# A change to a kernel

A Trainium2 kernel in raw Bass. Each change is traced through the code before it is run; then its result is given, and at the end why.

## The inputs

From the reference program:

~~~python
kernel_name = 'mk_decoder_postln_d2_seqx_r4_a55b09'
~~~

The reference program's inputs, by name, type and shape:

~~~text
x: float32 [4, 1024, 256]
ctx_1024: float32 [4, 77, 256]
L0_attn_rel_pos: float32 [1]
L0_attn_Wq: float32 [256, 256]
L0_attn_Wk: float32 [256, 256]
L0_attn_Wv: float32 [256, 256]
L0_attn_Wo: float32 [256, 256]
L0_xattn_W_out: float32 [256, 256]
L0_xattn_b_out: float32 [256]
L0_ffn_router_w: float32 [256, 64]
L0_ffn_router_b: float32 [64]
L0_ffn_w1: float32 [64, 256, 64]
L0_ffn_b1: float32 [64, 64]
L0_ffn_w2: float32 [64, 64, 256]
L0_ffn_b2: float32 [64, 256]
L0_ffn_sw1: float32 [2, 256, 512]
L0_ffn_sb1: float32 [2, 512]
L0_ffn_sw2: float32 [2, 512, 256]
L0_ffn_sb2: float32 [2, 256]
L1_attn_w_q: float32 [64, 256]
L1_attn_w_k: float32 [64, 256]
L1_attn_w_v: float32 [64, 256]
L1_attn_w_o: float32 [256, 64]
L1_attn_gate: float32 [1]
L1_attn_memory: float32 [64, 64]
L1_attn_memory_norm: float32 [64]
L1_xattn_W_q: float32 [256, 256]
L1_xattn_W_k: float32 [256, 256]
L1_xattn_W_v: float32 [256, 256]
L1_xattn_W_o: float32 [256, 256]
L1_xattn_b_o: float32 [256]
L1_ffn_router_w: float32 [8, 256]
L1_ffn_w_gate: float32 [8, 512, 256]
L1_ffn_w_up: float32 [8, 512, 256]
L1_ffn_w_down: float32 [8, 256, 512]
~~~

## The kernel

This version passes the check below. Parts that the changes do not touch are left out, as marked.

~~~python
from contextlib import ExitStack
import numpy as np
import concourse.bass as bass
from concourse import mybir
F32 = mybir.dt.float32
ALU = mybir.AluOpType
ACT = mybir.ActivationFunctionType
AX = mybir.AxisListType
P = 128
NB, SEQ, DM = 4, 1024, 256
NT = NB * SEQ
KC = DM // P
CTX = 77
XH, XD = 16, 16
# ... lines 15 to 17 left out
MEM = 64
STEPS = SEQ // P
LN_EPS = 1e-5
CLIP = 1e-6
# ... lines 22 to 38 left out
        for job, ring in jobs:
# ... lines 40 to 46 left out
class Shared:
    def __init__(self, nc, sems):
# ... lines 49 to 52 left out
        self.turned, self.ready = take(nc, sems, "turned"), take(nc, sems, "ready")
class Count:
    def __init__(self, sem):
        self.sem, self.n = sem, 0
# ... lines 57 to 131 left out
    for job in order:
# ... lines 133 to 144 left out
    for job in order:
        out.append(job)
        if job in behind:
# ... lines 148 to 161 left out
SEQUENCE1 = [
# ... lines 163 to 165 left out
    ("pv", 3, 3), ("q", 2, 1), ("x0t", 0, 0), ("x0t", 0, 1), ("mx", 2, 0), ("wout", 3, 0), ("mx", 2, 1), ("lqk", 0, 0),
    ("up", 1, 0), ("sig", 0, 0), ("mx", 2, 2), ("lv", 0, 0), ("ct", 1, 0), ("tri", 0, 0), ("tri", 0, 1), ("mx", 2, 3),
    ("wout", 3, 1),
]
def attention_phase(nc, sems, shared, layer, d, src, src_t, dst, dst_t, experts, prefetch, lists, slots, weights, page_ends,
                    spare=None, route=None, block=None,
                    over=(), kept=(), late_on_pool=None, late_on_vector=None, units=None):
    first = layer == 0
    order = with_units(steady(SEQUENCE0)) if first else with_late(steady(SEQUENCE1))
    prep_jobs = [] if first else [(("key", b, 0), "narrow") for b in range(NB)]
    plan = Banks(prep_jobs + bank_jobs(order), {"wide": ["w"], "narrow": [0, 1, 2, 3]}, shared.uses)
    score_scale = 1.0 if first else float(XD) ** -0.5
    E = experts
    R, K = (R0, K0) if first else (R1, K1)
    TS = NB * P
    with ExitStack() as ctx:
        def sb(name, shape, dt=F32):
            return ctx.enter_context(nc.sbuf_tensor(f"{name}_{layer}", shape, dt))
        def sem(name):
            return take(nc, sems, f"{name}_{layer}")
# ... lines 186 to 188 left out
        ident = sb("ident", [P, P])
        head_mask = sb("head_mask", [P, P // XD])
        mask2 = sb("mask2", [P, 2])
        sel_at = sb("sel_at", [P, 4])
        sel = sb("sel", [P, 4, CTX])
        causal = sb("causal", [P, P])
        keys = sb("keys", [P, NB, KC, 2 * CTX])
        vals = sb("vals", [CTX, NB, XH, 2 * XD])
        wout = sb("wout", [P, KC, DM])
        bout = sb("bout", [P, DM])
        router = sb("router", [P, KC, E])
# ... lines 200 to 216 left out
        ctx_t = pt[:, 0, 0:NB * KC * CTX].rearrange("p (b c k) -> p b c k", b=NB, c=KC)
# ... lines 218 to 225 left out
        before = sb("before", [P, P])
        ones_sq = sb("ones_sq", [P, P])
        ones_row = sb("ones_row", [P, E])
        pages_i = sb("pages_i", [P, 2, 2, E], mybir.dt.int32)
        pages = sb("pages", [P, 2, E])
        base = sb("base", [P, E])
# ... lines 232 to 236 left out
        counts = sb("counts", [P, NB + 1, E])
        place = sb("place", [P, NB, E])
        slot = sb("slot", [P, NB, K])
        if first:
            xt = units.sw2[:].rearrange("p (k c n) m -> p k c (n m)", k=2, c=KC)
            wqk = sb("wqk", [P, KC, 2 * DM])
            wv = sb("wv", [P, KC, DM])
            wo = sb("wo", [P, KC, DM])
            scale_qk = sb("scale_qk", [P, 4, P])
            decay_s = sb("decay_s", [P, 2])
            block_mask = sb("block_mask", [P, P])
            state_mask = sb("state_mask", [P, 2, 4, RD])
            router_b = sb("router_b", [P, E])
            b2 = sb("b2", [E, DM])
            sb2 = sb("sb2", [P, 2, DM])
            qk = units.sw1[:].rearrange("p c (a n) -> p (c a) n", a=2)
            v, kr = (units.sx[:, k].rearrange("p c (b n) -> p (c b) n", b=2) for k in range(2))
# ... lines 254 to 260 stand in the diff
            x2s = sb("x2s", [P, NB, DM])
            rest = sb("rest", [P, NB, E])
            turned, ratio = sb2[:].rearrange("p a n -> p (a n)"), rest[:].rearrange("p b e -> p (b e)")
            cw = sb("cw", [P, NB, E])
            cwt = sb("cwt", [E, TS])
            qt = x1t
        else:
            xt, qt = (units.sw2[:].rearrange("p (k c n) m -> p k c (n m)", k=2, c=KC)[:, k] for k in range(2))
            wlin = sb("wlin", [P, KC, 3, MEM])
            wo = sb("wo", [P, DM])
            wq = sb("wq", [P, KC, DM])
            wk = sb("wk", [P, KC, DM])
            wv = sb("wv", [P, KC, DM])
            memory = sb("memory", [P, MEM + 1])
            mem_norm = sb("mem_norm", [P, MEM])
            gate = sb("gate", [P, 1])
            mixw = sb("mixw", [P, 2])
            small = sb("small", [P, 4])
            iota = sb("iota", [P, E])
# ... lines 280 to 282 left out
            sigk = sb("sigk", [P, NB, MEM])
            v = sb("v", [P, NB, MEM + 1])
            tri = sb("tri", [P, 2, 2, P])
            state = sb("state", [P, 2, 2 * (MEM + 1)])
            den = sb("den", [P, 2, 3, 4])
            part = sb("part", [P, 2, 2, 2, MEM])
            comb = sb("comb", [P, NB, MEM])
            combt = sb("combt", [P, 2 * P])
            x2 = units.sw1[:].rearrange("p k (b n) -> p k b n", b=NB)
            top_u = sb("top_u", [P, NB, 8], mybir.dt.uint32)
            top_i = sb("top_i", [P, NB * K1])
            hot = sb("hot", [P, NB, K1, E])
# ... lines 295 to 300 stand in the diff
        xt_in = [sem(f"xt_in{k}") for k in range(2)] if first else None
        mv_done = [sem("mv1_done"), sem("mv2_done")]
        rstd = [sem("rstd1"), sem("rstd2")]
        x1_done = sem("x1_done")
        att_done = sem("att_done")
# ... lines 306 to 319 left out
        else:
            gate_exp = sem("gate_exp")
            sig_done = sem("sig_done")
            comb_done = sem("comb_done")
        def filled(eng, job):
            k, use = plan.place[job]
            eng.wait_ge(full[k], use + 1)
            return psum[k]
        def emptied(eng, job):
            k, use = plan.place[job]
            eng.wait_ge(free[k], use + 1)
        def empties(ins, job):
            ins.then_inc(free[plan.place[job][0]], 1)
        def col(t):
            return t.rearrange("(c p) n -> p c n", p=P)
        def blanks(i):
            most = [(NB * P * K0 * (n + 1) // R0 + E - 1) // CLEAR + 1 for n in range(STEPS)]
            return range(most[i - 1] if i else 0, most[i])
        def clearing(n):
# ... lines 339 to 363 stand in the diff
            for of_before, count in over:
                eng.wait_ge(of_before, count)
        @block.sync
        def _(sp):
# ... lines 368 to 373 left out
            def load_t(i):
                span = slice(i * P, (i + 1) * P)
                if first:
                    for b in range(NB):
# ... lines 378 to 385 stand in the diff
            load_t(1)
            prefetch(sp, 0)
            if first:
                sp.wait_ge(pool_ready, 3)
            out_rows = dst.rearrange("(b s) n -> s b n", b=NB)
            for n in range(STEPS + 3 if first else 0):
                for k, at in clearing(n):
                    sp.dma_start(lists[at * CLEAR * R0:(at + 1) * CLEAR * R0, :].rearrange("(p t) n -> p t n", p=P),
                                 zero[:].unsqueeze(1).broadcast_to([P, CLEAR * R0 // P, DM])).then_inc(blank[k], 16)
# ... lines 395 to 400 left out
                if 0 < n and n + 1 < STEPS:
                    filled(sp, ("x1t", n - 1, 0))
                    filled(sp, ("x1t", n - 1, 1))
# ... lines 404 to 412 left out
                if n + 2 < STEPS:
                    filled(sp, ("v", n, 1))
                    filled(sp, ("qk", n, 3))
                    load_t(n + 2)
                if n == STEPS - 1:
                    filled(sp, ("v", n, 1))
                    filled(sp, ("qk", n, 3))
                    sp.dma_start(units.sw2[:], d["sw2"].rearrange("e (c p) n -> p (e c) n", p=P)).then_inc(units.sw2_in, 16)
                    filled(sp, ("up", n, 0))
# ... lines 422 to 432 left out
            for n in range(0 if first else STEPS + 3):
# ... lines 434 to 438 left out
                if 2 <= n < STEPS:
                    filled(sp, ("x1t", n - 2, 0))
                    filled(sp, ("x1t", n - 2, 1))
# ... lines 442 to 453 left out
        def _(pool):
            step = Step(pool, shared.pool_step)
            def norm_scale(which, i):
                var, mean = mv[:, which, :, 1], mv[:, which, :, 0]
                pool.wait_ge(mv_done[which], 2 * (i + 1))
                step(nc.gpsimd.tensor_tensor(rs[:, which, 0], var, eps[:], ALU.add))
                nc.gpsimd.tensor_tensor(rs[:, which, 2], mean, minus[:], ALU.mult)
                step(nc.gpsimd.tensor_tensor(rs[:, which, 1], rs[:, which, 0], half[:], ALU.pow))
                nc.gpsimd.tensor_tensor(rs[:, which, 3], rs[:, which, 2], rs[:, which, 1], ALU.mult)\
# ... lines 463 to 467 left out
            nc.gpsimd.memset(half[:], -0.5)
            nc.gpsimd.memset(minus[:], -1.0)
            nc.gpsimd.memset(eps[:], LN_EPS).then_inc(pool_ready, 1)
            nc.gpsimd.memset(peak[:], 0.0).then_inc(pool_ready, 1)
# ... lines 472 to 478 stand in the diff
                    pool.wait_ge(pool_ready, POOL_READY - 1 + n)
            for stage, i, part_no in order:
                if stage == "late":
                    late_on_pool(pool, i)
                if stage == "ln1":
                    norm_scale(0, i)
                if stage == "ln1" and not first:
                    pool.wait_ge(x1_done, NB * (i + 1))
                    if i >= ahead:
                        emptied(pool, ("wout", i - ahead, 1))
                    nc.gpsimd.tensor_tensor(x1b[:, i % ahead], x[:, i % 2], bout[:].unsqueeze(1).broadcast_to([P, NB, DM]), ALU.add)\
# ... lines 490 to 511 left out
                                in_=x2[:, i % 2, b, :], in_offset=None).then_inc(scattered[i % 2], 16)
            if first:
                pool.wait_ge(blank[STEPS - 1], 16 * len(blanks(STEPS - 1)))
        @block.scalar
        def _(act):
# ... lines 517 to 524 stand in the diff
                pair = slice(2 * p, 2 * p + 2)
                if stage == "unit":
                    units.activate(nc, act, i, wide[:, 0])
                if stage in ("v", "kt"):
                    ps = filled(act, job)
                    move((v if stage == "v" else kr)[:, pair], ps[:].rearrange("p (b n) -> p b n", b=2), job)
                if stage == "mix":
                    ps = filled(act, job)
                    move(ot[:, :, p * 2 * P:(p + 1) * 2 * P], ps[:].rearrange("p (c n) -> p c n", c=KC), job)
                if stage in ("x0t", "x1t", "x2t"):
                    out = {"x0t": xt, "x1t": x1t, "x2t": x2t}[stage]
                    ps = filled(act, job)
# ... lines 537 to 540 left out
                if stage == "lqk":
                    if i:
                        act.wait_ge(sig_done, i)
                    ps = filled(act, job)
                    nc.scalar.activation(grow[:, 0], ps[:], ACT.Exp)
                    empties(nc.scalar.activation(grow[:, 1], ps[:], ACT.Relu), job)
                if stage == "lv":
                    move(vt[:], filled(act, job)[:, 0:2 * P], job)
                if stage == "kvt":
                    ps = filled(act, job)
                    nc.scalar.activation(sigk[:], ps[:, 0:NB * MEM].rearrange("p (b n) -> p b n", b=NB), ACT.Copy)
                    move(v[:, :, 0:MEM], ps[:, NB * MEM:].rearrange("p (b n) -> p b n", b=NB), job)
                if stage == "ct":
                    move(combt[:], filled(act, job)[:, 0:2 * P], job)
                if stage == "q":
                    move(qt[:, p], filled(act, job)[:], job)
                if stage == "mt":
                    move(peak_t[:], filled(act, job)[:], job)
                if stage == "sc":
                    ps = filled(act, job)
                    empties(nc.scalar.activation(pt[0:CTX, p % 2].rearrange("k (j n) -> k j n", j=4), ps[0:CTX],
# ... lines 562 to 565 left out
                if stage == "cwt":
                    ps = filled(act, job)
# ... lines 568 to 583 left out
        def _(dve):
            step = Step(dve, shared.dve_step)
            made = [0]
            def make(ins):
                made[0] += 1
                ins.then_inc(ready, 1)
                dve.wait_ge(ready, made[0])
            def norm_sums(which, job, z, residual):
                stage, i, p = job
                if first or stage == "wout":
# ... lines 594 to 598 left out
                ps = filled(dve, job)
                empties(nc.vector.tensor_tensor(z[:, of], ps[:].rearrange("p (b n) -> p b n", b=2), residual[:, of],
                                                ALU.add), job)
# ... lines 602 to 609 left out
            begin_here(dve)
            if first:
                nc.vector.memset(state[:], 0.0).then_inc(state_done, 1)
                make(nc.vector.memset(total[:], 0.0))
            else:
# ... lines 615 to 662 stand in the diff
                    dve.wait_ge(x1_done, NB * (i + 1))
                    nc.vector.tensor_tensor(x1b[:, i % ahead], x[:, i % 2], bout[:].unsqueeze(1).broadcast_to([P, NB, DM]),
                                            ALU.add).then_inc(x1b_done, 1)
                if stage == "qk":
                    ps = filled(dve, job)
                    empties(nc.vector.tensor_tensor(
                        qk[:, p].rearrange("p (b n) -> p b n", b=NB), ps[:].rearrange("p (b n) -> p b n", b=NB),
                        scale_qk[:, p].unsqueeze(1).broadcast_to([P, NB, P]), ALU.mult), job)
                if stage == "ret":
                    ps = filled(dve, job)
                    empties(nc.vector.tensor_tensor(
                        prob[:, p].rearrange("p (m n) -> p m n", n=P), ps[:].rearrange("p r (m n) -> p (r m) n", n=P),
                        causal[:].unsqueeze(1).broadcast_to([P, 16, P]), ALU.mult), job)
                if stage == "up" and first:
                    ps = filled(dve, job)
                    added = ps[:, 0:NB * 2 * RD].rearrange("p (b g n) -> p b g n", b=NB, g=2)
                    dve.wait_ge(state_done, i + 1)
                    for g in range(2):
                        ins = nc.vector.scalar_tensor_tensor(out=total[:, :, g], in0=total[:, :, g],
                                                             scalar=decay_s[:, g:g + 1], in1=added[:, :, g],
                                                             op0=ALU.mult, op1=ALU.add)
                    empties(ins, job)
                    emptied(dve, job)
                    for g in range(2):
                        ins = nc.vector.tensor_tensor(
                            state[:, :, g], total[:, :, g].unsqueeze(2).broadcast_to([P, NB, 4, RD]),
                            state_mask[:, g].unsqueeze(1).broadcast_to([P, NB, 4, RD]), ALU.mult)
                    ins.then_inc(state_done, 1)
                if stage == "sig":
                    emptied(dve, ("lqk", i, 0))
                    nc.vector.scalar_tensor_tensor(out=sig[:].rearrange("p a b n -> p (a b n)"), in0=grow[:, 0],
                                                   scalar=1.0, in1=grow[:, 1], op0=ALU.min, op1=ALU.add)\
                        .then_inc(sig_done, 1)
                if stage == "tri":
                    ps = filled(dve, job)
                    empties(nc.vector.tensor_tensor(tri[:, p], ps[:, 0:2 * P].rearrange("p (b n) -> p b n", b=2),
                                                    causal[:].unsqueeze(1).broadcast_to([P, 2, P]), ALU.mult), job)
                if stage == "num":
                    ps = filled(dve, job)
                    two = ps[:, 0:4 * (MEM + 1)].rearrange("p (b a n) -> p b a n", b=2, a=2)
                    four = [den[:, p, m].rearrange("p (b a) -> p b a", b=2) for m in range(3)]
                    step(nc.vector.tensor_scalar(four[0], two[:, :, :, MEM], CLIP, None, ALU.max))
                    step(nc.vector.reciprocal(den[:, p, 1], den[:, p, 0]))
                    step(nc.vector.tensor_tensor(four[2], four[1], mixw[:].unsqueeze(1).broadcast_to([P, 2, 2]),
                                                 ALU.mult))
                    for a in range(2):
                        ins = nc.vector.tensor_tensor(part[:, p, a], two[:, :, a, 0:MEM],
                                                      four[2][:, :, a].unsqueeze(2).broadcast_to([P, 2, MEM]), ALU.mult)
                    empties(ins, job)
                    emptied(dve, job)
                    nc.vector.tensor_tensor(comb[:, p:NB:2], part[:, p, 0], part[:, p, 1], ALU.add)\
                        .then_inc(comb_done, 1)
                if stage == "up" and not first:
                    ps = filled(dve, job)
                    if i:
                        emptied(dve, ("up", i - 1, 0))
                    empties(nc.vector.tensor_tensor(state[:, :, 0:MEM + 1], state[:, :, 0:MEM + 1],
                                                    ps[:, 0:2 * (MEM + 1)].rearrange("p (b n) -> p b n", b=2),
                                                    ALU.add), job)
                if stage == "wo":
                    dve.wait_ge(x_in[i % 2], 16 * (i // 2 + 1))
                    norm_sums(0, job, x[:, i % 2], x[:, i % 2])
                if stage == "wout":
                    dve.wait_ge(x1b_done, i + 1)
                    ago = 3 if first else 1
                    if i >= ago:
                        dve.wait_ge(x2_done, NB * (i + 1 - ago))
                        if first:
                            emptied(dve, ("b2", i - ago, 1))
                            filled(dve, ("x2t", i - ago, 1))
                            dve.wait_ge(scattered[i % 3], 16 * NB * K0 * (i // 3))
                    norm_sums(1, job, z2[i % ago], x1b[:, i % ahead])
                if stage == "mx":
                    ps = filled(dve, job)
                    if i == 0:
                        dve.wait_ge(pool_ready, 2)
                    empties(nc.vector.tensor_reduce(
                        peak[:, p].rearrange("p (j n) -> p j n", j=4)[:, :, 0:4],
                        ps[:, :, 0:4 * CTX].rearrange("p j (n k) -> p j n k", n=4), AX.X, ALU.max, negate=True), job)
                if stage == "pv":
                    ps = filled(dve, job)
                    empties(nc.vector.transpose(turned[:], ps[:]), job)
                    emptied(dve, job)
                    step(nc.vector.reciprocal(rden[:], turned[:].rearrange("p (g e) -> p g e", e=2 * XD)[:, :, XD]))
# ... lines 747 to 776 left out
                if stage == "top" and first:
# ... lines 778 to 781 left out
                    step(nc.vector.tensor_tensor(rest[:], chosen[:], ex[:], ALU.mult))
                    if i:
                        dve.wait_ge(sent_cw, 16 * i)
                    nc.vector.tensor_tensor(cw[:], rest[:], tsum[:, 1].unsqueeze(2).broadcast_to([P, NB, E]),
                                            ALU.mult).then_inc(cw_done, 1)
                    for b in range(NB):
                        ins = nc.vector.tensor_tensor(counts[:, b + 1], counts[:, b], chosen[:, b], ALU.add)
# ... lines 789 to 791 left out
                if stage == "top" and not first:
# ... lines 793 to 796 left out
                    step(nc.vector.tensor_tensor(hot[:].rearrange("p b k e -> p (b k) e"),
                                                 iota[:].unsqueeze(1).broadcast_to([P, NB * K1, E]),
                                                 top_i[:].unsqueeze(2).broadcast_to([P, NB * K1, E]), ALU.is_equal))
                    nc.vector.tensor_tensor(weights[:, :, i, :], top8[:, :, 0:K1],
                                            tsum[:, 1].unsqueeze(2).broadcast_to([P, NB, K1]), ALU.mult)
                    step(nc.vector.tensor_tensor(chosen[:], hot[:, :, 0], hot[:, :, 1], ALU.add))
                    for b in range(NB):
                        ins = nc.vector.tensor_tensor(counts[:, b + 1], counts[:, b], chosen[:, b], ALU.add)
# ... lines 805 to 807 left out
                if stage == "rank":
                    ps = filled(dve, job)
                    ranks = ps[:, 0:NB * E].rearrange("p (b e) -> p b e", b=NB)
                    ends = page_ends[:, i]
                    step(nc.vector.tensor_scalar(pages_i[:, 0], ps[:, NB * E:(NB + 2) * E]
                                                 .rearrange("p (a e) -> p a e", a=2), float(R - 1), None, ALU.add))
# ... lines 814 to 816 left out
                    nc.vector.tensor_scalar(book[:, 3], pages[:, 0], float(R), None, ALU.mult)
                    step(nc.vector.tensor_tensor(book[:, 0], pages[:, 1], pages[:, 0], ALU.subtract))
                    step(nc.vector.tensor_tensor_scan(ends, ones_row[:], book[:, 0],
                                                      page_ends[:, i - 1, E - 1:E] if i else 0.0, ALU.mult, ALU.add))
                    step(nc.vector.tensor_tensor(book[:, 1], ends, book[:, 0], ALU.subtract))
                    step(nc.vector.tensor_tensor(book[:, 1], book[:, 1], pages[:, 0], ALU.subtract))
                    step(nc.vector.scalar_tensor_tensor(out=book[:, 2], in0=book[:, 1], scalar=float(R),
                                                        in1=base[:], op0=ALU.mult, op1=ALU.subtract))
                    if first and i:
                        dve.wait_ge(sent_place, 16 * i)
                    nc.vector.tensor_tensor(place[:], ranks, base[:].unsqueeze(1).broadcast_to([P, NB, E]), ALU.add)
                    empties(nc.vector.tensor_tensor(late[:], ranks, book[:, 3].unsqueeze(1)
                                                    .broadcast_to([P, NB, E]), ALU.is_ge), job)
                    emptied(dve, job)
                    step(nc.vector.scalar_tensor_tensor(out=book[:, 1], in0=book[:, 0], scalar=0.0,
                                                        in1=book[:, 2], op0=ALU.is_gt, op1=ALU.mult))
                    step(nc.vector.tensor_tensor(base[:], base[:], book[:, 1], ALU.add))
                    step(nc.vector.tensor_tensor(late[:], late[:], book[:, 2].unsqueeze(1)
                                                 .broadcast_to([P, NB, E]), ALU.mult))
                    step(nc.vector.tensor_tensor(place[:], place[:], late[:], ALU.add))
                    if first:
                        step(nc.vector.tensor_tensor(place[:], place[:], chosen[:], ALU.mult))
# ... lines 839 to 841 left out
                    else:
                        step(nc.vector.tensor_tensor(placed[:], hot[:],
                                                     place[:].unsqueeze(2).broadcast_to([P, NB, K1, E]), ALU.mult))
                        step(nc.vector.tensor_reduce(slot[:], placed[:], AX.X, ALU.add))
                    nc.vector.tensor_copy(slots[:, :, i, :], slot[:]).then_inc(slot_done, 1)
                    if i + 1 < STEPS:
                        dve.wait_ge(mask_done, i + 1)
                        step(nc.vector.tensor_copy(counts[:, 0], counts[:, NB]))
                if stage == "b2":
                    ps = filled(dve, job)
# ... lines 852 to 854 left out
                    empties(nc.vector.tensor_tensor(x2s[:, pair], ps[:].rearrange("p (b n) -> p b n", b=2),
                                                    z2[i % 3][:, pair], ALU.add), job)
        @block.tensor
        def _(pe):
# ... lines 859 to 864 left out
            def fills(ins, job):
                ins.then_inc(full[plan.place[job][0]], 1)
            def quarter(r):
                return slice(32 * r, 32 * (r + 1))
# ... lines 869 to 876 stand in the diff
                        for c in range(KC):
                            mm(out[:, g * CTX:(g + 1) * CTX], wk[:, c, g * P:(g + 1) * P], ctx_t[:, b, c],
                               start=c == 0, stop=c == KC - 1)
# ... lines 880 to 890 stand in the diff
                    units.inward(nc, pe, i, wide[:, 0])
                    if i:
                        units.outward(nc, pe, i - 1, [wide[:, 1], wide[:, 2]])
                if stage in MARKS:
                    continue
                if stage in ("tri", "num") or (stage == "wo" and not first):
# ... lines 897 to 901 left out
                if stage == "qk":
                    pe.wait_ge(xt_in[i % 2], 64 * (i // 2 + 1))
                    for c in range(KC):
                        ins = mm(out[:], wqk[:, c, p * P:(p + 1) * P], xt[:, i % 2, c], start=c == 0, stop=c == KC - 1)
                    fills(ins, job)
                if stage == "v":
                    pe.wait_ge(xt_in[i % 2], 64 * (i // 2 + 1))
                    for bb in range(2):
                        for c in range(KC):
                            ins = mm(out[:, bb * DM:(bb + 1) * DM], xt[:, i % 2, c, toks(2 * p + bb)], wv[:, c],
                                     start=c == 0, stop=c == KC - 1)
                    fills(ins, job)
                if stage == "kt":
                    for a in range(2, 4):
                        emptied(pe, ("qk", i, a))
                    for bb in range(2):
                        for c in range(KC):
                            ins = tr(out[:, (bb * KC + c) * P:(bb * KC + c + 1) * P], qk[:, 2 + c, toks(2 * p + bb)],
                                     ident[:])
# ... lines 921 to 931 left out
                if stage == "mix":
# ... lines 933 to 935 left out
                    for bb in range(2):
                        b = 2 * p + bb
                        for g in range(2):
                            at = g * 2 * P + bb * P
                            for r in range(4):
                                mm(out[quarter(r), at:at + P], state[:, b, g, r], qk[:, g, toks(b)], start=True,
                                   stop=False, skip_group_check=True)
                            for r in range(4):
                                h = 4 * g + r
                                of = (r * 4 + bb * 2 + g) * P
                                ins = mm(out[quarter(r), at:at + P], v[:, b, h * RD:(h + 1) * RD],
                                         prob[:, p, of:of + P], start=False, stop=True, skip_group_check=True)
# ... lines 948 to 960 left out
                if stage == "wo" and first:
                    emptied(pe, ("mix", i, p))
                    for bb in range(2):
                        for c in range(KC):
                            ins = mm(out[:, bb * DM:(bb + 1) * DM], ot[:, c, toks(2 * p + bb)], wo[:, c],
                                     start=c == 0, stop=c == KC - 1)
                    fills(ins, job)
                if stage in ("x0t", "x1t", "x2t"):
# ... lines 969 to 972 left out
                    for bb in range(2):
                        b = 2 * p + bb
                        of = x[:, i % 2, b] if stage != "x2t" else z2[i % 3][:, b] if first else x2[:, i % 2, b]
                        for c in range(KC):
                            ins = tr(out[:, (bb * KC + c) * P:(bb * KC + c + 1) * P], of[:, c * P:(c + 1) * P], ident[:])
# ... lines 978 to 1178 left out
def feed_phase(nc, sems, shared_sems, d, w1, w_in, lists, page_ends, results, slots, weights, last_x2, last_slots, src, src_t, dst,
# ... lines 1180 to 1184 left out
    with ExitStack() as ctx:
        def sb(name, shape, dt=F32):
            return ctx.enter_context(nc.sbuf_tensor(f"e_{name}", shape, dt))
        def sem(name):
            return take(nc, sems, f"e_{name}")
# ... lines 1190 to 1196 left out
        base = spare[:, 4096:5120].rearrange("p (b n) -> p b n", b=NB)
        same = last_x2.rearrange("p b n -> p (b n)").rearrange("p (b k e) -> p b k e", b=2, k=K0)
        ident = sb("ident", [P, P])
# ... lines 1200 to 1238 left out
        ready = shared_sems.ready
        loads2 = [(ident[:], d["ident"]), (tile_no[:], d["tile_no"].rearrange("p b k -> p (b k)"))]
# ... lines 1241 to 1251 left out
        def scale(pool, s):
            pool.wait_ge(mv_done, s + 1)
            nc.gpsimd.tensor_tensor(mv[:, s % 2, :, 2], mv[:, s % 2, :, 1], eps[:], ALU.add).then_inc(ve_done, 1)
# ... lines 1255 to 1332 left out
        def _(sp):
# ... lines 1334 to 1340 left out
            def load_rows(s):
                if s:
                    sp.wait_ge(base_sent, 16 * s)
                sp.dma_start(base, by_step[s * P:(s + 1) * P]).then_inc(base_in, 16)
            def send_base(s):
                sp.wait_ge(sy_used, s + 1)
                sp.dma_start(out_by_step[s * P:(s + 1) * P], base).then_inc(base_sent, 16)
# ... lines 1348 to 1389 left out
        def _(pool):
# ... lines 1391 to 1401 left out
            nc.gpsimd.memset(eps[:], LN_EPS).then_inc(ready, 1)
            pool.wait_ge(ready, 1)
# ... lines 1404 to 1604 left out
def gated_phase(nc, sems, shared, d, wg, wu, w_in, lists, page_ends, results, slots, weights, src, dst, block, over,
# ... lines 1606 to 1611 left out
    with ExitStack() as ctx:
        def sb(name, shape, dt=F32):
            return ctx.enter_context(nc.sbuf_tensor(f"d_{name}", shape, dt))
        def sem(name):
            return take(nc, sems, f"d_{name}")
# ... lines 1617 to 1620 left out
        ident = sb("ident", [P, P])
# ... lines 1622 to 1629 left out
        gate = sb("gate", [P, 2, H1])
# ... lines 1631 to 1640 left out
        consts, wd_in = sem("consts"), sem("wd_in")
# ... lines 1642 to 1653 left out
        loads = [(ident[:], d["ident"]), (tile_no[:], d["tile_no"].rearrange("p b k -> p (b k)"))]
# ... lines 1655 to 1662 left out
        def _(sp):
# ... lines 1664 to 1675 left out
            for dst_ap, src_ap in loads:
                sp.dma_start(dst_ap, src_ap).then_inc(consts, 16)
# ... lines 1678 to 1704 left out
        def _(pool):
            begin_here(pool)
            nc.gpsimd.memset(half[:], -0.5)
            nc.gpsimd.memset(eps[:], LN_EPS).then_inc(shared.ready, 1)
            pool.wait_ge(shared.ready, 2)
# ... lines 1710 to 1720 left out
            def scale(u):
                pool.wait_ge(mv_done, u + 1)
                nc.gpsimd.tensor_tensor(mv[:, u % 4, 2:3], mv[:, u % 4, 1:2], eps[:], ALU.add).then_inc(ve_done, 1)
# ... lines 1724 to 1733 left out
        def _(act):
# ... lines 1735 to 1740 left out
            for T in range(PAGES1):
# ... lines 1742 to 1744 left out
                nc.scalar.activation(gate[:, T % 2], gp[T % 2][:], ACT.Silu).then_inc(g_done, 1)
# ... lines 1746 to 1748 left out
        def _(dve):
# ... lines 1750 to 1756 left out
            dve.wait_ge(consts, 16 * len(loads))
# ... lines 1758 to 1779 left out
            for kind, n in order:
                if kind == "tile":
# ... lines 1782 to 1787 left out
                    nc.vector.tensor_tensor(h[:, n % 2], gate[:, n % 2], up[n % 2][:], ALU.mult).then_inc(h_done, 1)
# ... lines 1789 to 1792 left out
                if kind == "sum":
# ... lines 1794 to 1801 left out
                    nc.vector.scalar_tensor_tensor(out=sum_of, in0=picked[:, n % NG, 1], scalar=weights[:, b, s, 1:2],
                                                   in1=sum_of, op0=ALU.mult, op1=ALU.add).then_inc(summed, 1)
# ... lines 1804 to 1808 left out
                if kind == "norm":
                    s, b = n // NB, n % NB
                    dve.wait_ge(rstd, n + 1)
                    nc.vector.tensor_scalar(acc[:, s % NA, b], acc[:, s % NA, b], mv[:, n % 4, 0:1], mv[:, n % 4, 3:4],
                                            ALU.subtract, ALU.mult).then_inc(out_done, 1)
        @block.tensor
        def _(pe):
# ... lines 1816 to 1849 left out
            pe.wait_ge(consts, 16 * len(loads))
            pe.wait_ge(plan, PLANNED - 1)
            tr(hp[0:1, 0:P], of_page[:], ident[:]).then_inc(shared.turned, 1)
# ... lines 1853 to 1861 left out
def decoder(nc, a, out):
# ... lines 1863 to 1871 left out
    layer0.update(wq=a["L0_wq"], wk=a["L0_wk"], wv=a["L0_wv"], wo=a["L0_wo"], wout=a["L0_wout"], bout=a["L0_bout"],
                  router=a["L0_router"], router_b=a["L0_router_b"], b2=a["L0_b2"], sb2=a["L0_sb2"],
                  sw1=a["L0_sw1"], sw2=a["L0_sw2"], sb1=a["L0_sb1"])
    layer1 = {k: a[k] for k in ("ident", "head_mask", "ctx_t", "causal", "iota", "before", "ones_sq")}
    layer1.update(wq1=a["L1_mq"], wk1=a["L1_mk"], wv1=a["L1_mv"], wo1=a["L1_mo"], gate=a["L1_gate"],
                  memory=a["L1_memory"], mem_norm=a["L1_norm"], mem_norm_rows=a["L1_norm_rows"],
                  wq=a["L1_wq"], wk=a["L1_wk"], wv=a["L1_wv"], wout=a["L1_wout"], bout=a["L1_bout"],
                  router=a["L1_router"])
    with ExitStack() as ctx:
        big = ctx.enter_context(nc.sbuf_tensor("big", [P, 4 * 4096], F32))
# ... lines 1882 to 1900 left out
        with nc.Block() as block:
# ... lines 1902 to 1905 left out
            over, kept, late_on_pool, late_on_vector = feed_phase(
                nc, sems, shared, dict(w2=a["L0_w2"], b1=a["L0_b1"], ident=a["ident"], tile_no=a["dest"]), as_cols[0], w_in, lists0, page_ends0, results0,
# ... lines 1908 to 1913 left out
            gated_phase(nc, sems, shared, dict(wd=a["L1_wd"], ident=a["ident"], tile_no=a["dest"]), as_cols[0], as_cols[1], w_in,
# ... lines 1915 to 1975 left out
~~~

## The check

Each version is built for the chip and then run in the instruction-level simulator with its race detector on. The run must end, and the outputs must be finite and agree with the reference within bounds. A version can fail by a data race, a semaphore race, a deadlock, NaN or inf, wrong values, a read of memory that it has not written, or a refusal by the build. The simulator fills memory that was never written with NaN and refuses most reads of bytes that still belong to an earlier tile. The race detector takes semaphore waits and drains, with what follows from them, as order. Queue order serves between TensorE's matmuls and transposes, except in the row-tile case below; on another engine it does not order a compute instruction's write after an earlier compute instruction's read, whatever the distance. It also counts as data races, when nothing orders them, two engines on one PSUM bank and 32-partition quadrant, reads included; two matmuls from different row tiles of one tiling mode into one bank and quadrant; and two Pool instructions in which different Q7 cores both read or both write the same 16 partitions, the cores being counted from each operand's start partition. A wait on an engine's compute instruction covers its earlier compute instructions. Most reads of SBUF or PSUM bytes last written under another tensor's name are refused, padding included.

## Change 1, to the kernel above

~~~diff
--- before.py
+++ after.py
@@ -254,7 +254,7 @@
             prob = spare[:, 0:4096].rearrange("p (h n) -> p h n", h=2)
             z2 = [spare[:, n:n + 1024].rearrange("p (b n) -> p b n", b=NB) for n in (7168, 6144)] + z2
             zero = sb("zero", [P, DM])
-            ctx_rows = prob[0:CTX, 0, 0:NB * DM].rearrange("k (b n) -> k b n", b=NB)
+            ctx_rows = spare[0:CTX, 4096:4096 + NB * DM].rearrange("k (b n) -> k b n", b=NB)
             total = sb("total", [P, NB, 2, RD])
             state = sb("state", [P, NB, 2, 4, RD])
             ot = sb("ot", [P, KC, TS])
@@ -295,6 +295,7 @@
             placed = sb("placed", [P, NB, K1, E])
         full, free = shared.full, shared.free
         consts = sem("consts")
+        consts_soon = sem("consts_soon") if first else None
         ready = sem("ready")
         pool_ready = sem("pool_ready")
         x_in = [sem(f"x_in{k}") for k in range(2)]
@@ -339,25 +340,31 @@
             if n < 3:
                 return [(0, at) for at in blanks(0)[n * 2:(n + 1) * 2]]
             return [(n - 2, at) for at in blanks(n - 2)] if n - 2 < STEPS else []
-        loads = [(ident[:], d["ident"]), (head_mask[:], d["head_mask"]), (causal[:], d["causal"]),
-                 (wout[:], col(d["wout"])), (bout[:], d["bout"]), (router[:], col(d["router"])),
-                 (before[:], d["before"]), (ones_sq[:], d["ones_sq"]),
-                 (ctx_t, d["ctx_t"].rearrange("b (c p) n -> p b c n", p=P))]
+        loads = [(ident[:], d["ident"]), (head_mask[:], d["head_mask"])]
+        others = [(causal[:], d["causal"]), (wout[:], col(d["wout"])), (bout[:], d["bout"]), (router[:], col(d["router"])),
+                  (before[:], d["before"]), (ones_sq[:], d["ones_sq"])]
+        context = (ctx_t, d["ctx_t"].rearrange("b (c p) n -> p b c n", p=P))
         if first:
-            loads += [(wqk[:, :, 0:DM], col(d["wq"])), (wqk[:, :, DM:], col(d["wk"])), (wv[:], col(d["wv"])),
-                      (wo[:], col(d["wo"])), (scale_qk[:, 0:2], d["decay_q"]), (decay_s[:], d["decay_s"]),
-                      (block_mask[:], d["block_mask"]),
+            loads = [loads[1]] + others[1:] + [context]
+            others = []
+            soon = [(wv[:], col(d["wv"])), (wqk[:, :, 0:DM], col(d["wq"])), (wqk[:, :, DM:], col(d["wk"])),
+                    (scale_qk[:, 0:2], d["decay_q"]), (decay_s[:], d["decay_s"]), (block_mask[:], d["block_mask"]),
+                    (causal[:], d["causal"]), (ident[:], d["ident"])]
+            loads += [(wo[:], col(d["wo"])),
                       (router_b[:], d["router_b"].broadcast_to([P, E])), (b2[:], d["b2"]),
                       (sb2[:], d["sb2"]),
                       (ctx_rows, d["ctx"].rearrange("b k n -> k b n"))]
         else:
+            soon = []
+            loads = [context, (wk[:], col(d["wk"])), (wv[:], col(d["wv"]))] + loads
             loads += [(wlin[:, :, 0], col(d["wq1"])), (wlin[:, :, 1], col(d["wk1"])), (wlin[:, :, 2], col(d["wv1"])),
-                      (wq[:], col(d["wq"])), (wk[:], col(d["wk"])), (wv[:], col(d["wv"])),
-                      (mem_norm[:], d["mem_norm_rows"]), (gate[:], d["gate"]), (iota[:], d["iota"])]
+                      (mem_norm[:], d["mem_norm_rows"])]
+            others = [(gate[:], d["gate"])] + others + [(wq[:], col(d["wq"])), (iota[:], d["iota"])]
             for h in range(2):
                 rows_h = slice(h * MEM, (h + 1) * MEM)
-                loads += [(wo[rows_h], d["wo1"]), (memory[rows_h, 0:MEM], d["memory"]),
-                          (memory[rows_h, MEM:], d["mem_norm"])]
+                others += [(wo[rows_h], d["wo1"])]
+                loads += [(memory[rows_h, 0:MEM], d["memory"]), (memory[rows_h, MEM:], d["mem_norm"])]
+        CONSTS = 16 * (len(loads) + len(others))
         READY = 24 if first else 24
         POOL_READY = 5 if first else 2
         def begin_here(eng):
@@ -378,8 +385,10 @@
                         sp.dma_start(xt[:, i % 2, :, b * P:(b + 1) * P],
                                      src_t[b, :, span].rearrange("(c p) n -> p c n", p=P)).then_inc(xt_in[i % 2], 16)
             begin_here(sp)
+            load_t(0)
+            for dst_ap, src_ap in soon:
+                sp.dma_start(dst_ap, src_ap).then_inc(consts_soon, 16)
             load(0)
-            load_t(0)
             for dst_ap, src_ap in loads:
                 sp.dma_start(dst_ap, src_ap).then_inc(consts, 16)
             load(1)
@@ -472,7 +481,7 @@
             if first:
                 nc.gpsimd.memset(zero[:], 0.0).then_inc(pool_ready, 1)
             pool.wait_ge(pool_ready, POOL_READY - (2 if first else 0))
-            pool.wait_ge(consts, 16 * len(loads))
+            pool.wait_ge(consts, CONSTS)
             if first:
                 for n in range(ES):
                     nc.gpsimd.tensor_tensor(b2[:], b2[:], sb2[0:E, n], ALU.add).then_inc(pool_ready, 1)
@@ -517,8 +526,10 @@
             def move(out, in_, job):
                 empties(nc.scalar.activation(out, in_, ACT.Copy), job)
             begin_here(act)
+            for dst_ap, src_ap in others:
+                act.dma_start(dst_ap, src_ap).then_inc(consts, 16)
             if not first:
-                act.wait_ge(consts, 16 * len(loads))
+                act.wait_ge(consts, CONSTS)
                 nc.scalar.activation(small[:, 0:1], gate[:], ACT.Exp, scale=-1.0).then_inc(gate_exp, 1)
             for job in order:
                 stage, i, p = job
@@ -615,48 +626,54 @@
                 make(nc.vector.memset(state[:], 0.0))
                 make(nc.vector.memset(v[:], 1.0))
             make(nc.vector.memset(vals[:], 1.0))
-            dve.wait_ge(consts, 16 * len(loads))
-            make(nc.vector.tensor_reduce(mask2[:], head_mask[:].rearrange("p (m h) -> p h m", h=2), AX.X, ALU.add))
-            make(nc.vector.tensor_reduce(sel_at[:], ident[:].rearrange("p (r n) -> p n r", r=4)[:, 0:4], AX.X, ALU.add))
-            make(nc.vector.tensor_copy(sel[:], sel_at[:].unsqueeze(2).broadcast_to([P, 4, CTX])))
-            make(nc.vector.memset(ones_row[:], 1.0))
-            make(nc.vector.memset(base[:], 0.0))
-            make(nc.vector.memset(counts[:], 0.0))
             if first:
+                dve.wait_ge(consts_soon, 16 * len(soon))
                 make(nc.vector.reciprocal(scale_qk[:, 2:4], scale_qk[:, 0:2]))
                 make(nc.vector.tensor_scalar(scale_qk[:, 2:4], scale_qk[:, 2:4], float(RD) ** -0.5, None, ALU.mult))
                 for g in range(2):
                     make(nc.vector.tensor_scalar(state_mask[:, g].rearrange("p r n -> p (r n)"), block_mask[:],
                                                  decay_s[:, g:g + 1], None, ALU.mult))
-            else:
-                dve.wait_ge(gate_exp, 1)
-                make(nc.vector.tensor_scalar(small[:, 1:2], small[:, 0:1], 1.0, None, ALU.add))
-                make(nc.vector.reciprocal(small[:, 2:3], small[:, 1:2]))
-                make(nc.vector.tensor_scalar(mixw[:, 0:1], small[:, 2:3], -1.0, 1.0, ALU.mult, ALU.add))
-                make(nc.vector.tensor_reduce(small[:, 3:4], mem_norm[:], AX.X, ALU.add))
-                make(nc.vector.tensor_scalar(small[:, 3:4], small[:, 3:4], CLIP, None, ALU.is_ge))
-                make(nc.vector.tensor_tensor(mixw[:, 1:2], small[:, 3:4], small[:, 2:3], ALU.mult))
-                make(nc.vector.tensor_copy(state[:, :, MEM + 1:], memory[:].unsqueeze(1)
-                                           .broadcast_to([P, 2, MEM + 1])))
-            for b in range(NB):
-                if first:
-                    kin, vin = ctx_t[:, b], ctx_rows[:, b]
-                else:
-                    ps = filled(dve, ("key", b, 0))
-                    kin = ps[:, 0:KC * CTX].rearrange("p (c k) -> p c k", c=KC)
-                    vin = ps[0:CTX, DM:2 * DM]
-                for h in range(2):
-                    make(nc.vector.tensor_scalar(keys[:, b, :, h * CTX:(h + 1) * CTX], kin, mask2[:, h:h + 1], None,
-                                                 ALU.mult))
-                ins = nc.vector.tensor_copy(vals[:, b, :, 0:XD], vin.rearrange("k (g e) -> k g e", e=XD))
-                if first:
-                    make(ins)
-                else:
-                    empties(ins, ("key", b, 0))
-                    emptied(dve, ("key", b, 0))
-            assert made[0] == READY, made
+            def lay_out():
+                dve.wait_ge(consts, CONSTS)
+                make(nc.vector.tensor_reduce(mask2[:], head_mask[:].rearrange("p (m h) -> p h m", h=2), AX.X, ALU.add))
+                make(nc.vector.tensor_reduce(sel_at[:], ident[:].rearrange("p (r n) -> p n r", r=4)[:, 0:4], AX.X, ALU.add))
+                make(nc.vector.tensor_copy(sel[:], sel_at[:].unsqueeze(2).broadcast_to([P, 4, CTX])))
+                make(nc.vector.memset(ones_row[:], 1.0))
+                make(nc.vector.memset(base[:], 0.0))
+                make(nc.vector.memset(counts[:], 0.0))
+                if not first:
+                    dve.wait_ge(gate_exp, 1)
+                    make(nc.vector.tensor_scalar(small[:, 1:2], small[:, 0:1], 1.0, None, ALU.add))
+                    make(nc.vector.reciprocal(small[:, 2:3], small[:, 1:2]))
+                    make(nc.vector.tensor_scalar(mixw[:, 0:1], small[:, 2:3], -1.0, 1.0, ALU.mult, ALU.add))
+                    make(nc.vector.tensor_reduce(small[:, 3:4], mem_norm[:], AX.X, ALU.add))
+                    make(nc.vector.tensor_scalar(small[:, 3:4], small[:, 3:4], CLIP, None, ALU.is_ge))
+                    make(nc.vector.tensor_tensor(mixw[:, 1:2], small[:, 3:4], small[:, 2:3], ALU.mult))
+                    make(nc.vector.tensor_copy(state[:, :, MEM + 1:], memory[:].unsqueeze(1)
+                                               .broadcast_to([P, 2, MEM + 1])))
+                for b in range(NB):
+                    if first:
+                        kin, vin = ctx_t[:, b], ctx_rows[:, b]
+                    else:
+                        ps = filled(dve, ("key", b, 0))
+                        kin = ps[:, 0:KC * CTX].rearrange("p (c k) -> p c k", c=KC)
+                        vin = ps[0:CTX, DM:2 * DM]
+                    for h in range(2):
+                        make(nc.vector.tensor_scalar(keys[:, b, :, h * CTX:(h + 1) * CTX], kin, mask2[:, h:h + 1], None,
+                                                     ALU.mult))
+                    ins = nc.vector.tensor_copy(vals[:, b, :, 0:XD], vin.rearrange("k (g e) -> k g e", e=XD))
+                    if first:
+                        make(ins)
+                    else:
+                        empties(ins, ("key", b, 0))
+                        emptied(dve, ("key", b, 0))
+                assert made[0] == READY, made
+            if not first:
+                lay_out()
             for job in order:
                 stage, i, p = job
+                if first and job == ("mx", 0, 0):
+                    lay_out()
                 if stage == "late":
                     late_on_vector(dve, i)
                 if stage == "res":
@@ -869,8 +886,10 @@
             def toks(b):
                 return slice(b * P, (b + 1) * P)
             begin_here(pe)
-            pe.wait_ge(consts, 16 * len(loads))
-            if not first:
+            if first:
+                pe.wait_ge(consts_soon, 16 * len(soon))
+            else:
+                pe.wait_ge(consts, CONSTS)
                 for b in range(NB):
                     out = take_bank(("key", b, 0))
                     for g in range(KC):
@@ -880,11 +899,16 @@
                     for c in range(KC):
                         ins = mm(out[0:CTX, DM:2 * DM], ctx_t[:, b, c], wv[:, c], start=c == 0, stop=c == KC - 1)
                     fills(ins, ("key", b, 0))
-            pe.wait_ge(ready, READY)
             if first:
                 pe.wait_ge(state_done, 1)
+            else:
+                pe.wait_ge(ready, READY)
             for job in order:
                 stage, i, p = job
+                if first and job == ("wo", 0, 0):
+                    pe.wait_ge(consts, CONSTS)
+                if first and job == ("mx", 0, 0):
+                    pe.wait_ge(ready, READY)
                 if stage == "unit":
                     if i == 0:
                         emptied(pe, ("sc", STEPS - 1, NB - 1))
~~~

### Trace

1. Hunks in order.
- `ctx_rows` moves from `prob[0:CTX, 0, 0:1024]`, which is `spare[0:77, 0:1024]`, to `spare[0:77, 4096:5120]`.
- A new semaphore `consts_soon` exists in layer 0 only.
- The constant loads are divided into `loads`, `others` and `soon`, with `CONSTS = 16 * (len(loads) + len(others))`.
- SP issues `load_t(0)`, then `soon`, then `load(0)`, then `loads`.
- Pool waits for `CONSTS`.
- ACT issues `others` and waits for `CONSTS` in layer 1.
- DVE's layer 0 setup becomes an early part plus `lay_out()`, called at job `("mx", 0, 0)`. Layer 1 calls `lay_out()` before the loop.
- PE in layer 0 waits for `consts_soon` first, for `CONSTS` at `("wo", 0, 0)` and for `READY` at `("mx", 0, 0)`.

2. Is any constant lost or counted wrongly?
- Layer 0 `loads` is head_mask, wout, bout, router, before, ones_sq, ctx_t, wo, router_b, b2, sb2, ctx_rows. That is 12 loads, with `others = []`, so `CONSTS` = 192.
- `soon` is wv, two wqk halves, scale_qk, decay_s, block_mask, causal, ident. That is 8 loads, 128. Every load of the old list appears once.
- Layer 1 `loads` is ctx_t, wk, wv, ident, head_mask, three wlin, mem_norm, plus two per h for memory. That is 9 + 4 = 13.
- Layer 1 `others` is gate, six from the shared list, wq, iota and two wo. That is 11.
- The sum is 24, so `CONSTS` = 384. The old list held 9 + 9 + 6 = 24. Nothing is lost.

3. In layer 1, SP and ACT both raise `consts`. Can a wait pass on a partial sum? Each DMA adds 16 in all, and every printed wait asks for the full total of 384. Only completion of all 24 reaches it, whichever queue runs ahead. ACT's writes follow `begin_here(act)`, which carries the same `over` waits as SP. ACT issues its DMAs before its own wait, so it does not block itself.

4. Count of `ready` in layer 0. `total` gives 1 and `vals` gives 2. Reciprocal and scaling of `scale_qk` give 4, and two state masks give 6. `lay_out` adds six to reach 12, then three per b for four b reaches 24. The assertion holds. In layer 1, state, v and vals give 3, six give 9, seven (from `small` to `state`) give 16, and two per b give 24. This also agrees. Each `make` waits on DVE, so increments and waits stay in sequence.

5. Early DVE reads in layer 0. `scale_qk[:, 0:2]`, `block_mask` and `decay_s` are read behind `dve.wait_ge(consts_soon, 128)`. `ret` reads `causal`, which is in `soon`. The `qk` jobs read `scale_qk[:, p]` for all four p, and columns 2:4 were written with `make` waits. `up` reads `decay_s`, `state_mask` and `total`, all finished. `sel_at` reads `ident` inside `lay_out`, after the same `soon` wait.

6. Early PE reads in layer 0. `qk` and `v` use `wqk`, `wv` and `xt`; the first two are covered by `consts_soon` at 128 and the last by `xt_in[0]` at 64, which is 4 × 16 from `load_t(0)`. `kt` uses `ident`, in `soon`. `mix` reads `state`; `pe.wait_ge(state_done, 1)` orders it after the memset. It also reads `v` from ACT and `prob` from DVE. The waits for those two are partly in left-out lines, but the removed `READY` wait could never have supplied per-step values. `wo` reads `wo` right after `pe.wait_ge(consts, CONSTS)`.

7. `bout` is no longer in a group DVE waits for early. If `res` at i = 0 precedes `mx`, is the read of `bout` unordered? DVE first does `dve.wait_ge(x1_done, NB * (i + 1))`. The x1 values depend on `wo` banks, and DVE gets those through `filled` after PE has waited for `CONSTS`. PE's wait therefore precedes DVE's read through the bank semaphore. The x1t and wout work likewise follows `wo` of that step in PE order by data need, so `wout` is covered.

8. Readers of `keys`, `sel`, `vals`. PE's `mx` at (0,0) waits for `ready` 24. `sc` and `pv` follow the maximum they need. `ones_row`, `base` and `counts` serve top and rank of step 0, downstream of attention. DVE has written them by then in `lay_out`, and PE has taken `READY`.

9. Do the two new stops form a cycle? DVE at `mx` waits only for `consts`, which comes from SP DMAs with no dependence on compute. PE at `mx` waits for DVE to reach the same job in the same `order`. All earlier DVE jobs are fed by PE jobs already issued, and `lay_out` takes no bank in layer 0. PE's stop at `wo` waits on SP alone. SP's later waits come after these loads. No cycle appears.

10. `ctx_t` lies in `pt[:, 0]` and is now read late. ACT's `sc` writes `pt`, but only after PE fills a score bank. PE's `sc` uses `keys`, after its wait for 24, which includes every DVE read of `ctx_t`. The write after read is closed by `pe.wait_ge(ready, READY)` and then `filled(act, job)`.

11. `ctx_rows` is also read late, while `ret` at i = 0 writes `spare[:, 0:4096]`. The new columns 4096:5120 are outside. `z2[0]` is 7168:8192 and `z2[1]` 6144:7168. The third entry is in left-out lines, but it is first written by `wout` at i = 2, long after `lay_out`. The feed phase's `base` uses exactly 4096:5120, in a later phase. Any other layer 0 alias there is not printed. Partitions 0:77 and shape 77 × 4 × 256 match the load.

12. `turned` aliases `sb2`, which Pool reads while adding `b2`. DVE writes `turned` at `pv`. Pool's `norm_scale` for ln1 comes after those adds, and x1, q and scores depend on its rstd, so the order reaches DVE. The old early DVE wait was not what supplied it.

13. SP now issues `load_t(0)` before `load(0)`. Their destinations are `xt` and `x`, with separate semaphores `xt_in` and `x_in`. In layer 1 `load_t` issues nothing. Only one semaphore is added; the total held is not printed.

14. Weighing: counts, coverage and progress all close on printed lines. The riskiest access is the late read of `ctx_rows` beside the pipeline's writes into `spare`, closed by the disjoint range `4096:4096 + NB * DM`. The late read of `ctx_t` closes by the wait for `READY` ahead of `mx`. The remaining doubt is an unseen alias in `spare` or `pt`. The forecast is a pass.

Verdict before the run: it passes the check (chance of passing: 80 in 100).

### Result

The version passed the check. It also gave the right result on a Trainium2 chip.

## Why change 1 passed

A near version failed with a data race:

~~~text
RaceCondition: Single-core race (core 0)
WRITE(big) without proper synchronization with prior op WRITE(big) that updates consts_0 to 192, but this WRITE only waited on consts_0 >= 0. The prior op is SDMA packets on HWDGE queue of SP (qSPDynamicHW) engines 0,1,2,3,4,5,6,7,8,9,10 (#24 on engine 0).
Prior Instruction I-76 :  SP DMACopy out=[dt.float32@big_set+8192:[[16384, 77], [256, 4], [1, 256]]] in=[dt.float32@in_ctx_set:[[256, 77], [19712, 4], [1, 256]]] queue=qSPDynamicHW mode=Copy oob_is_err=True cce_op=AluOpType.bypass single_packet=False ant_dge_precooked=True  update:S[consts_0]+=16
[cut]
~~~

From that version to this one:

~~~diff
--- before.py
+++ after.py
@@ -255,5 +255,5 @@
             z2 = [spare[:, n:n + 1024].rearrange("p (b n) -> p b n", b=NB) for n in (7168, 6144)] + z2
             zero = sb("zero", [P, DM])
-            ctx_rows = prob[0:CTX, 0, 0:NB * DM].rearrange("k (b n) -> k b n", b=NB)
+            ctx_rows = spare[0:CTX, 4096:4096 + NB * DM].rearrange("k (b n) -> k b n", b=NB)
             total = sb("total", [P, NB, 2, RD])
             state = sb("state", [P, NB, 2, 4, RD])
~~~

The tightest place is `spare`. DVE used to wait for every constant before its job loop, and PE waited for the constants and for `READY`. Now DVE's early wait and PE's first wait are on `consts_soon`. `lay_out()` waits for `CONSTS` and reads `ctx_rows` only at `("mx", 0, 0)`. `ret` at step 0 writes `prob`, which is `spare[:, 0:4096]`, and may run while the context load is still in flight. `ctx_rows = spare[0:CTX, 4096:4096 + NB * DM]` puts the load in columns 4096 to 5119, outside `prob`.

The near version kept `prob[0:CTX, 0, 0:NB * DM]`, columns 0 to 1023. Its message names the DMA into `big_set+8192`, 77 partitions by 4 by 256, raising `consts_0` to 192, which is the last of 12 loads. A later write to `big` had waited only for `consts_0 >= 0`. That writer is cut from the message; likely it is DVE's `ret` write of `prob`.

Before the change, `dve.wait_ge(consts, 16 * len(loads))` and the `make` waits protected the same overlap. The deciding rule is the checker's: a write needs a semaphore path from an earlier write of the same bytes by a DMA on SP's queue. The Trainium skill's DMA page agrees that only the full completion count shows that the data has landed. The version passed on the chip too; the near version on a chip is not run.

The trace in hindsight. Step 11 decided it: `ret` at step 0 writes columns 0 to 4095 and the context load fills 4096 to 5119. The near version's message confirms that danger. Recounting gives 12 loads and 192, 8 `soon` loads and 128, 24 loads and 384 in layer 1, and `READY` 24 in both layers.

Steps 7 to 9 lean on job lists not printed in full, step 6 on left-out waits for `v` and `prob`, and step 13 on the left-out body of `load`. The check's pass settles, for the simulator, the doubts over unseen aliases in `spare` and `pt` and over the semaphore total.

To carry over. When a wait for constant loads is moved later so that compute can start early, list every buffer those loads fill through an alias, and check that no job now ahead of the wait writes the same columns.
